# A change to a kernel

A Trainium2 kernel in Tile for eight cores. Each change is traced through the code before it is run; then its result is given, and at the end why.

## The inputs

From the reference program:

~~~python
kernel_name = 'mk_adj_preln_d2_adj_r2_16781a'
_drawn_inputs = setup_float32
def setup_float32(seed: int=0):
    np.random.seed(seed)
    _w = jnp.asarray
    def _rec_inputs():
        import jax
        import jax.numpy as jnp
        _gk = jax.random.key(0)
        x = -0.0002928 + 1 * jax.random.normal(jax.random.fold_in(_gk, 1), (4096, 256), jnp.float32)
        _a = jax.random.bernoulli(jax.random.fold_in(_gk, 2), 0.000976562, (4096, 4096))
        _af = _a.astype(jnp.float32)
        adj = _af
        return (x, adj)
    x, adj = _rec_inputs()
    def _L0_gnn_setup():
        import jax, jax.numpy as jnp
        import numpy as np
        N = 4096
        D_IN = 256
        D_OUT = 256
        NEG_BIG = -9000000000000000.0
        key = jax.random.key(0)
        kx, ka, kw, kb, kn, ke = jax.random.split(key, 6)
        x = jax.random.normal(kx, (N, D_IN), dtype=jnp.float32)
        adj = (jax.random.uniform(ka, (N, N)) > 0.9).astype(jnp.float32)
        stdv = 1.0 / np.sqrt(D_OUT)
        weight = jax.random.uniform(kw, (D_IN, D_OUT), minval=-stdv, maxval=stdv, dtype=jnp.float32)
        bias = jax.random.uniform(kb, (D_OUT,), minval=-stdv, maxval=stdv, dtype=jnp.float32)
        node_w = jax.random.uniform(kn, (D_IN, 1), minval=-1.0, maxval=1.0, dtype=jnp.float32)
        stdv_e = 1.0 / np.sqrt(D_IN)
        edge_w = jax.random.uniform(ke, (D_IN, D_IN), minval=-stdv_e, maxval=stdv_e, dtype=jnp.float32)
        return {'x': x, 'adj': adj, 'weight': weight, 'bias': bias, 'node_w': node_w, 'edge_w': edge_w}
    _L0_gnn_all = _L0_gnn_setup()
    _L0_gnn_in = {k: v for k, v in _L0_gnn_all.items() if k in ('weight', 'bias', 'node_w', 'edge_w')}
    del _L0_gnn_all
    def _L1_gnn_setup():
        import jax, jax.numpy as jnp
        import numpy as np
        N = 4096
        DIN = 256
        DOUT = 256
        key = jax.random.key(0)
        k1, k2, k3 = jax.random.split(key, 3)
        H_in = jax.random.normal(k1, (N, DIN), dtype=jnp.float32)
        u = jax.random.uniform(k2, (N, N), dtype=jnp.float32)
        upper = (u < 0.005).astype(jnp.float32)
        upper = jnp.triu(upper, k=1)
        A = upper + upper.T
        limit = np.sqrt(6.0 / (DIN + DOUT)).astype(np.float32)
        W = jax.random.uniform(k3, (DIN, DOUT), dtype=jnp.float32, minval=-limit, maxval=limit)
        return {'H_in': H_in, 'A': A, 'W': W}
    _L1_gnn_all = _L1_gnn_setup()
    _L1_gnn_in = {k: v for k, v in _L1_gnn_all.items() if k in ('W',)}
    del _L1_gnn_all
    return {'x': x, 'adj': adj, 'L0_gnn_weight': _L0_gnn_in['weight'], 'L0_gnn_bias': _L0_gnn_in['bias'], 'L0_gnn_node_w': _L0_gnn_in['node_w'], 'L0_gnn_edge_w': _L0_gnn_in['edge_w'], 'L1_gnn_W': _L1_gnn_in['W']}
def setup_float32(seed=0):
    import zlib
    import numpy as np
    out = dict(_drawn_inputs(seed))
    spreads = {}
    factors = {'L0_gnn_weight': 8.0, 'L0_gnn_node_w': 8.0, 'L0_gnn_edge_w': 8.0}
    for name, (base, spread) in spreads.items():
        noise = np.random.default_rng([zlib.crc32(name.encode()), seed]).standard_normal(out[name].shape)
        drawn = base * np.exp(spread * noise) if base else spread * noise
        out[name] = jnp.asarray(drawn.astype(out[name].dtype))
    for name, factor in factors.items():
        out[name] = (out[name] * factor).astype(out[name].dtype)
    return out
def setup_inputs():
    return {k: jnp.asarray(v).astype(jnp.bfloat16) for k, v in setup_float32(0).items()}
~~~

## The kernel

This version passes the check below.

~~~python
from contextlib import ExitStack
import concourse.bass as bass
from concourse import mybir
from concourse import masks
from concourse.libnrt import CoreAddress, get_dma_mask_from_physical
from concourse.replica_groups import logical_to_physical_core_id
F32 = mybir.dt.float32
BF = mybir.dt.bfloat16
ALU = mybir.AluOpType
ACT = mybir.ActivationFunctionType
AX = mybir.AxisListType
RG = [list(range(8))]
NEG = -9000000000000000.0
EPS = 1e-5
R8 = ("core_a", "core_b", "hbm")
def input_shard_spec():
    return {"adj": (R8, None), "x": (R8, None)}
def kernel(tc, ins, outs):
    with ExitStack() as es:
        _body(tc, ins, outs, es)
def _body(tc, ins, outs, es):
    nc = tc.nc
    adj, x = ins["adj"], ins["x"]
    W0, B0 = ins["L0_gnn_weight"], ins["L0_gnn_bias"]
    NW, EW, W1 = ins["L0_gnn_node_w"], ins["L0_gnn_edge_w"], ins["L1_gnn_W"]
    out = outs[0]
    V, S, T, G, SP = nc.vector, nc.scalar, nc.tensor, nc.gpsimd, nc.sync
    sb = es.enter_context(tc.sbuf_pool(name="sb", bufs=1))
    wk = es.enter_context(tc.sbuf_pool(name="wk", bufs=2))
    pse = es.enter_context(tc.psum_pool(name="pe", bufs=2))
    pst = es.enter_context(tc.psum_pool(name="pt", bufs=2))
    pso = es.enter_context(tc.psum_pool(name="po", bufs=1))
    psm = es.enter_context(tc.psum_pool(name="pm", bufs=1))
    es.enter_context(tc.manual_schedule())
    def sync_after(late, early, why):
        tc.add_manual_dep(late.ins, early.ins.name,
                          mybir.DependencyInfo(mybir.DependencyClass.Sync, mybir.DependencyReason.DATA), reason=why)
    xs = sb.tile([128, 4, 256], BF, name="xs")
    xv = x[:, :].rearrange("(t p) d -> p t d", p=128)
    SP.dma_start(out=xs[:, 0:1, :], in_=xv[:, 0:1, :])
    ew = sb.tile([128, 2, 256], BF, name="ew")
    SP.dma_start(out=xs[:, 1:2, :], in_=xv[:, 1:2, :])
    SP.dma_start(out=ew[:], in_=EW[:, :].rearrange("(a p) d -> p a d", p=128))
    SP.dma_start(out=xs[:, 2:4, :], in_=xv[:, 2:4, :])
    adjn = [sb.tile([128, 4096], BF, name=f"adjn{t}") for t in range(4)]
    SP.dma_start(out=adjn[0][:], in_=adj[0:128, :])
    nwb = sb.tile([128, 256], BF, name="nwb")
    bb = sb.tile([128, 256], BF, name="bb")
    w0 = sb.tile([128, 2, 256], BF, name="w0")
    w1 = sb.tile([128, 2, 256], BF, name="w1")
    SP.dma_start(out=nwb[:], in_=NW[:, 0:1].rearrange("d o -> o d").broadcast_to([128, 256]))
    nc.scalar.preload_act_table_set("natural_log_exp_and_others")
    ident = sb.tile([128, 128], BF, name="ident")
    masks.make_identity(nc, ident[:])
    identf = sb.tile([128, 128], F32, name="identf")
    V.tensor_copy(identf[:], ident[:])
    onesf = sb.tile([128, 128], F32, name="onesf")
    V.memset(onesf[:], 1.0)
    epst = sb.tile([128, 1], F32, name="epst")
    V.memset(epst[:], EPS)
    hT = [sb.tile([128, 8, 256], BF, name=f"hT{t}", tag=f"hT{t}") for t in range(4)]
    hN = [sb.tile([128, 8, 256], BF, name=f"hN{t}") for t in range(4)]
    la = sb.tile([128, 8, 4], F32, name="la")
    lg = sb.tile([128, 4], F32, name="lg")
    mv1 = sb.tile([128, 4, 2], F32, name="mv1")
    r1 = sb.tile([128, 4], F32, name="r1")
    b1 = sb.tile([128, 4], F32, name="b1")
    hb = sb.tile([128, 4, 256], BF, name="hb")
    hn = sb.tile([128, 4, 256], BF, name="hn")
    hTo = sb.tile([128, 4, 256], BF, name="hTo")
    qT = sb.tile([128, 2, 512], BF, name="qT")
    mm = sb.tile([128, 2, 256], BF, name="mm")
    et = sb.tile([128, 2, 256], BF, name="et")
    sts = {}
    def stats(t):
        sts[t] = wk.tile([128, 6], F32, name="st")
        V.bn_stats(sts[t][:], xs[:, t, :])
    def aggr(t):
        V.bn_aggr(mv1[:, t, :], sts[t][:])
    def rstd(a, b):
        S.activation(r1[:, a:b], mv1[:, a:b, 1], ACT.Ln, bias=epst[:])
        S.activation(r1[:, a:b], r1[:, a:b], ACT.Exp, scale=-0.5)
    def norm(t):
        V.scalar_tensor_tensor(b1[:, t:t + 1], mv1[:, t, 0:1], -1.0, r1[:, t:t + 1], ALU.mult, ALU.mult)
        V.tensor_scalar(hn[:, t, :], xs[:, t, :], r1[:, t:t + 1], b1[:, t:t + 1], ALU.mult, ALU.add)
    tps = {}
    def transp(t):
        tps[t] = pst.tile([128, 2, 128], BF, name="tp", tag="pt")
        for kh in range(2):
            T.transpose(tps[t][:, kh, :], hn[:, t, kh * 128:(kh + 1) * 128], ident[:])
    evs = {}
    def evac_h(t):
        src = tps[t][:].rearrange("p a b -> p (a b)")
        if t == 3:
            evs[t] = S.activation(hTo[:, t, :], src, ACT.Relu)
        else:
            evs[t] = V.tensor_scalar(hTo[:, t, :], src, 0.0, None, ALU.max)
    def relu_h(t):
        S.activation(hb[:, t, :], xs[:, t, :], ACT.Relu, bias=b1[:, t:t + 1], scale=r1[:, t:t + 1])
    qps = {}
    def q_mm(a, b):
        qp = psm.tile([128, 2, 128], F32, name="qp", tag="pm")
        n = (b - a) * 128
        for k2 in range(2):
            for kh in range(2):
                T.matmul(qp[:, k2, :n], lhsT=mm[:, kh, k2 * 128:(k2 + 1) * 128],
                         rhs=hTo[:, a:b, kh * 128:(kh + 1) * 128], start=(kh == 0), stop=(kh == 1))
        qps[a] = qp
    def q_ev(a, b):
        S.copy(qT[:, :, a * 128:b * 128], qps[a][:, :, :(b - a) * 128])
    cc0 = tc.collective(replica_groups=RG, shared_outs=[d[:] for d in hT + hN] + [la[:]], sems=9)
    cc = cc0.__enter__()
    waits = []
    def send(c, dst, src, sem):
        waits.append((dst, sem, c.remote_dma_broadcast_einops(dst[:], src, remote_sem=sem, repeat="R p f -> S p R f")))
    def settle(c):
        for dst, sem, inc in waits:
            c.wait_inc(sem, inc, acquire=[dst[:]])
        waits.clear()
    wz = sb.tile([128, 512], BF, name="wz")
    V.memset(wz[:], 0.0)
    warm = pse.tile([128, 2, 512], F32, name="warm", tag="e")
    for k in range(6):
        T.matmul(warm[:, k % 2, :], lhsT=wz[:, 0:128], rhs=wz[:], start=True, stop=True)
    stats(0)
    aggr(0)
    rstd(0, 1)
    stats(1)
    norm(0)
    transp(0)
    aggr(1)
    rstd(1, 2)
    stats(2)
    aggr(2)
    evac_h(0)
    send(cc, hT[0], hTo[:, 0, :], cc.sems[0])
    etp = pst.tile([128, 2, 2, 128], BF, name="etp", tag="pt")
    for kh in range(2):
        for nh in range(2):
            T.transpose(etp[:, nh, kh, :], ew[:, kh, nh * 128:(nh + 1) * 128], ident[:])
    S.copy(et[:], etp[:].rearrange("p a b c -> p a (b c)"))
    mp = pse.tile([128, 2, 256], F32, name="mp", tag="e")
    for kh in range(2):
        for nh in range(2):
            T.matmul(mp[:, kh, :], lhsT=et[:, nh, kh * 128:(kh + 1) * 128], rhs=et[:, nh, :], start=(nh == 0), stop=(nh == 1))
    norm(1)
    transp(1)
    stats(3)
    aggr(3)
    S.copy(mm[:], mp[:])
    rstd(2, 4)
    evac_h(1)
    send(cc, hT[1], hTo[:, 1, :], cc.sems[1])
    q_mm(0, 1)
    norm(2)
    transp(2)
    q_ev(0, 1)
    norm(3)
    evac_h(2)
    send(cc, hT[2], hTo[:, 2, :], cc.sems[2])
    def send_n(t, gate):
        send(cc, hN[t], hb[:, t, :], cc.sems[4 + t])
        sync_after(cc.last_trigger, gate, "hN order")
    jks = []
    def LOGIT(t):
        jk = wk.tile([128, 256], F32, name="jk", bufs=4)
        G.tensor_tensor(jk[:], hfs[t][:], nwb[:], ALU.mult)
        jks.append(jk)
    def LOGSUM(t):
        S.activation(jks[t][:], jks[t][:], ACT.Copy, accum_out=lg[:, t:t + 1])
    adjT = sb.tile([128, 32, 512], BF, name="adjT")
    x1 = sb.tile([128, 4, 256], F32, name="x1")
    gb = sb.tile([128, 4, 256], BF, name="gb")
    dinv = sb.tile([128, 4], F32, name="dinv")
    deg4 = sb.tile([128, 4, 4], F32, name="deg4")
    deg1 = sb.tile([128, 4], F32, name="deg1")
    na = sb.tile([128, 4], F32, name="na")
    gA = [sb.tile([128, 8, 256], BF, name=f"gA{t}") for t in range(4)]
    ngm = sb.tile([128, 1], F32, name="ngm")
    cms = [sb.tile([128, 4], F32, name=f"cm{t}") for t in range(4)]
    nmxs = [sb.tile([128, 1], F32, name=f"nmx{t}") for t in range(4)]
    pss = [sb.tile([128, 4], F32, name=f"ps{t}") for t in range(4)]
    scs = [sb.tile([128, 1], F32, name=f"sc{t}") for t in range(4)]
    xbs = [sb.tile([128, 256], F32, name=f"xb{t}") for t in range(4)]
    def pview(ap, c):
        return ap.rearrange("p (r t q) -> p t r q", r=8, t=4)[:, c]
    def r8(ap):
        return ap.rearrange("p (r q) -> p r q", r=8)
    nms, eps_, ems, pbs, pts, ptts, ops, ups = {}, {}, {}, {}, {}, {}, {}, {}
    def NM(n):
        t, c = divmod(n, 4)
        nms[n] = wk.tile([128, 1024], BF, name="nm", bufs=3)
        V.tensor_scalar(r8(nms[n][:]), pview(adjn[t][:], c), 0.0, NEG, ALU.is_le, ALU.mult)
    last_e = {}
    def E(n, between=None):
        t, c = divmod(n, 4)
        ep = eps_[n] = pse.tile([128, 2, 512], F32, name="ep", tag="e")
        for hh in range(2):
            if hh and between:
                between()
            for kh in range(2):
                last_e[n] = T.matmul(ep[:, hh, :], lhsT=qT[:, kh, t * 128:(t + 1) * 128],
                         rhs=hT[c][:, 4 * hh:4 * hh + 4, kh * 128:(kh + 1) * 128], start=(kh == 0), stop=(kh == 1))
    def MSK(n):
        t, c = divmod(n, 4)
        ems[n] = wk.tile([128, 1024], F32, name="em", bufs=6)
        V.tensor_tensor_reduce(ems[n][:], eps_[n][:].rearrange("p a b -> p (a b)"), nms[n][:],
                               1.0, -3.0e38, ALU.add, ALU.max, cms[t][:, c:c + 1])
        if c == 3:
            V.tensor_reduce(nmxs[t][:], cms[t][:], axis=AX.X, op=ALU.max, negate=True)
    def EXP(n):
        t, c = divmod(n, 4)
        pbs[n] = wk.tile([128, 1024], BF, name="pb", bufs=5)
        S.activation(pbs[n][:], ems[n][:], ACT.Exp, bias=nmxs[t][:], accum_out=pss[t][:, c:c + 1])
    def MUL(n):
        t, c = divmod(n, 4)
        (G if n in (2, 3, 5, 7, 9) else V).tensor_tensor(r8(pbs[n][:]), r8(pbs[n][:]), pview(adjn[t][:], c), ALU.mult)
    def PT(n):
        pts[n] = pst.tile([128, 8, 128], BF, name="ptp", tag="pt")
        for r in range(8):
            T.transpose(pts[n][:, r, :], pbs[n][:, r * 128:(r + 1) * 128], ident[:])
    def DPT(n):
        ptts[n] = wk.tile([128, 8, 128], BF, name="ptt", bufs=5)
        SP.dma_start_transpose(out=ptts[n][:], in_=pbs[n][:])
    def EVM(n):
        t, c = divmod(n, 4)
        ptts[n] = wk.tile([128, 8, 128], BF, name="ptt", bufs=5)
        V.tensor_tensor(ptts[n][:], pts[n][:], adjT[:].rearrange("p (r t) i -> p t r i", t=4)[:, c, :, t * 128:(t + 1) * 128], ALU.mult)
    def EV(n, eng):
        ptts[n] = wk.tile([128, 8, 128], BF, name="ptt", bufs=5)
        if eng == 0:
            S.copy(ptts[n][:], pts[n][:])
        else:
            V.tensor_copy(ptts[n][:], pts[n][:])
    def PV(n):
        t, c = divmod(n, 4)
        if c == 0:
            ops[t] = pso.tile([128, 2, 128], F32, name="op")
        for dh in range(2):
            for r in range(8):
                T.matmul(ops[t][:, dh, :], lhsT=hN[c][:, r, dh * 128:(dh + 1) * 128], rhs=ptts[n][:, r, :],
                         start=(c == 0 and r == 0 and dh == 0), stop=(c == 3 and r == 7 and dh == 1))
    def DEG(n):
        t, c = divmod(n, 4)
        dj = wk.tile([128, 1024], BF, name="dj", bufs=1)
        if t >= 2:
            V.tensor_scalar(dj[:], adjn[t][:, c * 1024:(c + 1) * 1024], 1.0, 0.0, ALU.mult, ALU.add, accum_out=deg4[:, t, c:c + 1])
            return
        S.activation(dj[:], adjn[t][:, c * 1024:(c + 1) * 1024], ACT.Copy, accum_out=deg4[:, t, c:c + 1])
    def SC(t):
        V.reduce_sum(scs[t][:], pss[t][:], axis=AX.X)
        V.reduce_sum(deg1[:, t:t + 1], deg4[:, t, :], axis=AX.X)
        V.reciprocal(scs[t][:], scs[t][:])
        V.tensor_scalar(deg1[:, t:t + 1], deg1[:, t:t + 1], 1.0, None, ALU.add)
        V.tensor_scalar(scs[t][:], scs[t][:], na[:, t:t + 1], None, ALU.mult)
    def XB(t):
        G.tensor_tensor(xbs[t][:], xs[:, t, :], bb[:], ALU.add)
    ots, mvs, r2s, b2s = {}, {}, {}, {}
    def OEV(t):
        ots[t] = wk.tile([128, 2, 128], BF, name="ot")
        V.tensor_copy(ots[t][:], ops[t][:])
    def U(t):
        ups[t] = psm.tile([128, 256], F32, name="up", tag="pm")
        for dh in range(2):
            T.matmul(ups[t][:], lhsT=ots[t][:, dh, :], rhs=w0[:, dh, :], start=(dh == 0), stop=(dh == 1))
    def X1a(t):
        V.scalar_tensor_tensor(x1[:, t, :], ups[t][:], scs[t][:], xbs[t][:], ALU.mult, ALU.add)
    def X1b(t):
        sts[t] = wk.tile([128, 6], F32, name="st")
        V.bn_stats(sts[t][:], x1[:, t, :])
    def X1c(t):
        mvs[t] = wk.tile([128, 2], F32, name="mv2")
        V.bn_aggr(mvs[t][:], sts[t][:])
    def X1d(t):
        r2s[t] = wk.tile([128, 1], F32, name="r2")
        V.tensor_scalar(r2s[t][:], mvs[t][:, 1:2], EPS, deg1[:, t:t + 1], ALU.add, ALU.mult)
    def X1(t):
        X1a(t)
        X1b(t)
        X1c(t)
        X1d(t)
    def LNR(t):
        S.activation(r2s[t][:], r2s[t][:], ACT.Ln)
        S.activation(r2s[t][:], r2s[t][:], ACT.Exp, scale=-0.5)
    def B2(t):
        b2s[t] = wk.tile([128, 1], F32, name="b2")
        V.scalar_tensor_tensor(b2s[t][:], mvs[t][:, 0:1], -1.0, r2s[t][:], ALU.mult, ALU.mult)
    def GR(t):
        S.activation(gb[:, t, :], x1[:, t, :], ACT.Relu, bias=b2s[t][:], scale=r2s[t][:])
    settle(cc)
    def tile3():
        transp(3)
        evac_h(3)
        send(cc, hT[3], hTo[:, 3, :], cc.sems[3])
        settle(cc)
        d1 = SP.dma_start(out=adjn[1][:], in_=adj[128:256, :])
        sync_after(d1, evs[3], "adj1 behind hT")
    E(0, tile3)
    hfs = []
    for t in range(4):
        hfs.append(wk.tile([128, 256], F32, name="hf", bufs=4))
        S.activation(hfs[t][:], xs[:, t, :], ACT.Relu, bias=b1[:, t:t + 1], scale=r1[:, t:t + 1])
    for t in range(4):
        relu_h(t)
    NM(0)
    NM(1)
    MSK(0)
    send_n(0, last_e[0])
    send_n(1, last_e[0])
    for t in range(4):
        LOGIT(t)
    NM(2)
    E(1)
    q_mm(1, 2)
    q_ev(1, 2)
    MSK(1)
    DEG(0)
    NM(3)
    E(2)
    d2 = SP.dma_start(out=adjn[2][:], in_=adj[256:384, :])
    sync_after(d2, last_e[1], "adj2 behind hN1")
    send_n(2, last_e[2])
    send_n(3, last_e[2])
    MSK(2)
    DEG(1)
    for t in range(4):
        LOGSUM(t)
    E(3)
    q_mm(2, 3)
    q_ev(2, 3)
    MSK(3)
    DEG(2)
    EXP(0)
    E(4)
    q_mm(3, 4)
    q_ev(3, 4)
    NM(4)
    NM(5)
    MSK(4)
    MUL(0)
    EXP(1)
    send(cc, la, lg[:], cc.sems[8])
    settle(cc)
    cc0.__exit__(None, None, None)
    E(5)
    MSK(5)
    MUL(1)
    DEG(3)
    NM(6)
    NM(7)
    SP.dma_start(out=bb[:], in_=B0[:].rearrange("(o d) -> o d", o=1).broadcast_to([128, 256]))
    SP.dma_start(out=w0[:], in_=W0[:, :].rearrange("(a p) d -> p a d", p=128))
    def adjt(c):
        SP.dma_start_transpose(out=adjT[:, c * 4:(c + 1) * 4, :], in_=adj[:, c * 512:(c + 1) * 512])
    SP.dma_start(out=adjn[3][:], in_=adj[384:512, :])
    SP.dma_start(out=w1[:], in_=W1[:, :].rearrange("(a p) d -> p a d", p=128))
    adjt(0)
    def NODE0():
        lmx = sb.tile([128, 1], F32, name="lmx")
        V.reduce_max(lmx[:], la[:], axis=AX.XY)
        sm = psm.tile([128, 128], F32, name="smt", tag="pm")
        T.transpose(sm[:1, :], lmx[:], identf[:])
        gm = sb.tile([1, 1], F32, name="gm")
        V.reduce_max(gm[:], sm[:1, :], axis=AX.X)
        smb = psm.tile([128, 1], F32, name="smb", tag="pm")
        T.matmul(smb[:], lhsT=onesf[:1, :], rhs=gm[:], start=True, stop=True)
        V.tensor_scalar(ngm[:], smb[:], -1.0, None, ALU.mult)
    def NODE1():
        le = sb.tile([128, 32], F32, name="le")
        ls = sb.tile([128, 1], F32, name="ls")
        S.activation(le[:], la[:].rearrange("p a b -> p (a b)"), ACT.Exp, bias=ngm[:], accum_out=ls[:])
        S.activation(na[:], lg[:], ACT.Exp, bias=ngm[:])
        ssb = psm.tile([128, 1], F32, name="ssb", tag="pm")
        T.matmul(ssb[:], lhsT=onesf[:], rhs=ls[:], start=True, stop=True)
        rs = sb.tile([128, 1], F32, name="rs")
        V.reciprocal(rs[:], ssb[:])
        V.tensor_scalar(na[:], na[:], rs[:], None, ALU.mult)
    yq = []
    fills = [(t, q, dh, r) for t in range(3) for q in range(4) for dh in range(2) for r in range(8)]
    def l1mm(t, q, dh, r, stop=False):
        T.matmul(yq[q][:, dh, :], lhsT=gA[t][:, r, dh * 128:(dh + 1) * 128], rhs=adjT[:, 4 * r + t, q * 128:(q + 1) * 128],
                 start=(t == 0 and r == 0 and dh == 0), stop=stop)
    def L1(k, lim=3):
        if not yq:
            for i in range(2):
                y = pse.tile([128, 2, 512], F32, name="yp", tag="e")
                yq.extend(y[:, j, 0:256].rearrange("p (a b) -> p a b", a=2) for j in range(2))
        for _ in range(k):
            if not fills or fills[0][0] > lim:
                return
            l1mm(*fills.pop(0))
    def L1own(t):
        for dh in range(2):
            T.matmul(yq[t][:, dh, :], lhsT=gb[:, t, dh * 128:(dh + 1) * 128], rhs=ident[:], start=False, stop=False)
    ccg0 = ccg = None
    def sendg(t):
        send(ccg, gA[t], gb[:, t, :], ccg.sems[t])
        settle(ccg)
    dm = range(4, 8)
    pv_at = {n: n + 1 for n in range(16)}
    adjt_at = {4: [], 5: [1], 6: [2], 7: [3, 4, 5, 6, 7]}
    for n in range(17):
        t, c = divmod(n - 5, 4)
        old = t if t in (0, 1) else None
        if n == 4:
            for k in range(4):
                XB(k)
        if n == 9:
            ccg0 = tc.collective(replica_groups=RG, shared_outs=[g[:] for g in gA], sems=4)
            ccg = ccg0.__enter__()
            sendg(0)
        if n + 6 < 16:
            E(n + 6)
        if n == 2:
            NODE0()
        if n == 3:
            NODE1()
        if n < 16 and n not in dm:
            PT(n)
        if c == 0 and old is not None:
            OEV(t)
        if n + 6 < 16:
            MSK(n + 6)
        for m in range(16):
            if pv_at[m] == n:
                PV(m)
        if n >= 12:
            L1(16 if n < 13 else 24, 0 if n < 14 else 1)
        if c == 0 and old is not None:
            U(t)
        if n == 14:
            U(2)
        if n + 2 < 16:
            EXP(n + 2)
        if c == 2 and old is not None:
            X1d(t)
            LNR(t)
        if c == 3 and old is not None:
            GR(t)
            if n >= 9:
                sendg(t)
        if n < 12 and n not in dm:
            EV(n, 0 if n in (1, 3, 8, 9) else 1)
        x1t = t if c == 1 and old is not None else None
        if x1t is not None:
            X1a(t)
        if n + 8 < 16:
            NM(n + 8)
        if x1t is not None:
            X1b(t)
        if n + 2 < 12:
            MUL(n + 2)
            if n + 2 in dm:
                DPT(n + 2)
                for a in adjt_at[n + 2]:
                    adjt(a)
        if x1t is not None:
            X1c(t)
        if c == 0 and old is not None:
            SC(t)
        if c == 2 and old is not None:
            B2(t)
        if n + 4 < 8:
            DEG(n + 4)
        for k in {9: [8], 10: [9, 10], 11: [11, 12], 12: [13], 13: [14], 14: [15]}.get(n, []):
            DEG(k)
        if 12 <= n < 16:
            EVM(n)
        if n == 12:
            SC(2)
        if n == 13:
            OEV(2)
        if n == 14:
            X1(2)
            LNR(2)
        if n == 15:
            B2(2)
            GR(2)
            sendg(2)
            SC(3)
    OEV(3)
    U(3)
    X1(3)
    LNR(3)
    B2(3)
    GR(3)
    send(ccg, gA[3], gb[:, 3, :], ccg.sems[3])
    settle(ccg)
    ccg0.__exit__(None, None, None)
    S.activation(dinv[:], deg1[:], ACT.Ln)
    S.activation(dinv[:], dinv[:], ACT.Exp, scale=-0.5)
    fills.sort(key=lambda f: f[1])
    def L1q(q):
        k = len([f for f in fills if f[1] == q])
        L1(k)
        L1own(q)
    oA = hT
    cco0 = tc.collective(replica_groups=RG, shared_outs=[o[:] for o in oA], sems=4)
    cco = cco0.__enter__()
    ov = out[:, :].rearrange("(r t p) d -> t p r d", r=8, p=128)
    def last(q):
        for dh in range(2):
            for r in range(8):
                l1mm(3, q, dh, r, stop=(dh == 1 and r == 7))
    yts, zps, zs = {}, {}, {}
    def YT(q):
        yts[q] = wk.tile([128, 2, 128], BF, name="yt")
        V.tensor_copy(yts[q][:], yq[q])
    def ZP(q):
        zps[q] = (psm if q % 2 else pso).tile([128, 256], F32, name="zp", tag="pm" if q % 2 else "op")
        for dh in range(2):
            T.matmul(zps[q][:], lhsT=yts[q][:, dh, :], rhs=w1[:, dh, :], start=(dh == 0), stop=(dh == 1))
    def ZO(q):
        z = wk.tile([128, 256], F32, name="z")
        V.scalar_tensor_tensor(z[:], zps[q][:], dinv[:, q:q + 1], x1[:, q, :], ALU.mult, ALU.add)
        V.tensor_tensor(oA[q][:, 0, :], z[:], x1[:, q, :], ALU.max)
    def OUT():
        for arm in tc.SwitchCoreId([mybir.EngineType.Pool, mybir.EngineType.SP]):
            node, chip = arm.node_id_4, arm.logical - arm.logical % 8
            phys = [logical_to_physical_core_id(chip + r, node) for r in range(8)]
            me, to = arm.logical % 8, CoreAddress.from_physical(phys[0])
            if me:
                for q in range(4):
                    cco.remote_dma(oA[q][:, me, :], oA[q][:, 0, :], remote_sem=cco.sems[q], pid=to.pnc, routing_id=to.rid,
                                   dma_engine_mask=get_dma_mask_from_physical(phys[me], phys[0]))
            else:
                cco.wait_entry_barrier(synchronizes=[])
                n_inc = sum(get_dma_mask_from_physical(p, phys[0]).bit_count() for p in phys[1:])
                for q in range(4):
                    cco.wait_inc(cco.sems[q], n_inc, acquire=[oA[q][:, 1:8, :]])
                    SP.dma_start(out=ov[q], in_=oA[q][:])
    L1q(0)
    L1(60)
    last(0)
    YT(0)
    L1q(1)
    last(1)
    ZP(0)
    YT(1)
    ZO(0)
    L1q(2)
    last(2)
    ZP(1)
    YT(2)
    ZO(1)
    L1q(3)
    last(3)
    ZP(2)
    YT(3)
    ZO(2)
    ZP(3)
    ZO(3)
    OUT()
    cco0.__exit__(None, None, None)
~~~

## The check

Each version is built for the chip and then run in the instruction-level simulator with its race detector on. The run must end, and the outputs must be finite and agree with the reference within bounds. A version can fail by a data race, a semaphore race, a deadlock, NaN or inf, wrong values, a read of memory that it has not written, or a refusal by the build. The simulator fills memory that was never written with NaN and refuses most reads of bytes that still belong to an earlier tile. Tile gives a tile its slot at its first write; tiles of one tag take their slots in the order in which the code first writes them, while other ready work may be reordered; a deadlock over slots is found when the kernel is built. The race detector takes semaphore waits and drains, with what follows from them, as order. Queue order serves between TensorE's matmuls and transposes, except in the row-tile case below; on another engine it does not order a compute instruction's write after an earlier compute instruction's read, whatever the distance. It also counts as data races, when nothing orders them, two engines on one PSUM bank and 32-partition quadrant, reads included; two matmuls from different row tiles of one tiling mode into one bank and quadrant; and two Pool instructions in which different Q7 cores both read or both write the same 16 partitions, the cores being counted from each operand's start partition. A wait on an engine's compute instruction covers its earlier compute instructions. Most reads of SBUF or PSUM bytes last written under another tensor's name are refused, padding included.

## Change 1, to the kernel above

~~~diff
--- before.py
+++ after.py
@@ -352,9 +352,9 @@
     SP.dma_start(out=w0[:], in_=W0[:, :].rearrange("(a p) d -> p a d", p=128))
     def adjt(c):
         SP.dma_start_transpose(out=adjT[:, c * 4:(c + 1) * 4, :], in_=adj[:, c * 512:(c + 1) * 512])
+    adjt(0)
     SP.dma_start(out=adjn[3][:], in_=adj[384:512, :])
     SP.dma_start(out=w1[:], in_=W1[:, :].rearrange("(a p) d -> p a d", p=128))
-    adjt(0)
     def NODE0():
         lmx = sb.tile([128, 1], F32, name="lmx")
         V.reduce_max(lmx[:], la[:], axis=AX.XY)
@@ -396,7 +396,7 @@
     def sendg(t):
         send(ccg, gA[t], gb[:, t, :], ccg.sems[t])
         settle(ccg)
-    dm = range(4, 8)
+    dm = range(0)
     pv_at = {n: n + 1 for n in range(16)}
     adjt_at = {4: [], 5: [1], 6: [2], 7: [3, 4, 5, 6, 7]}
     for n in range(17):
@@ -405,10 +405,9 @@
         if n == 4:
             for k in range(4):
                 XB(k)
-        if n == 9:
+        if n == 8:
             ccg0 = tc.collective(replica_groups=RG, shared_outs=[g[:] for g in gA], sems=4)
             ccg = ccg0.__enter__()
-            sendg(0)
         if n + 6 < 16:
             E(n + 6)
         if n == 2:
@@ -437,10 +436,10 @@
             LNR(t)
         if c == 3 and old is not None:
             GR(t)
-            if n >= 9:
+            if n >= 8:
                 sendg(t)
         if n < 12 and n not in dm:
-            EV(n, 0 if n in (1, 3, 8, 9) else 1)
+            EV(n, 0 if n in (1, 3, 5, 6, 7, 8, 9) else 1)
         x1t = t if c == 1 and old is not None else None
         if x1t is not None:
             X1a(t)
@@ -450,9 +449,8 @@
             X1b(t)
         if n + 2 < 12:
             MUL(n + 2)
-            if n + 2 in dm:
-                DPT(n + 2)
-                for a in adjt_at[n + 2]:
+            if n == 0:
+                for a in range(1, 8):
                     adjt(a)
         if x1t is not None:
             X1c(t)
~~~

### Trace

**Step 1. The hunks.**
- `adjt(0)` moves ahead of the `adjn[3]` and `w1` loads on SP. It writes `adjT[:, 0:4, :]`.
- `dm = range(0)`: tiles 4..7 leave `DPT` for `PT` (tag `pt`, PSUM) and `EV` (`ptt`).
- `ccg0` is entered at `n == 8`, no longer at 9, and the separate `sendg(0)` is dropped.
- The gate becomes `if n >= 8: sendg(t)`, touching `gA`, `gb` and `ccg.sems`.
- The engine list of `EV` gains 5, 6, 7 (ScalarE); tile 4 goes to VectorE.
- At `n == 0`, `adjt(1)` to `adjt(7)` are issued on SP.

**Step 2. Is `adjT` still written in full before it is read?** Each `adjt(c)` takes `adj[:, c * 512:(c + 1) * 512]`, 512 rows by 512 columns, to `adjT[:, 4c:4c+4, :]`. Here `adjt(0)` writes slots 0..3 and `range(1, 8)` writes slots 4..31. That makes 32 of 32, each once. The earliest readers are at n = 12: `L1(16 ...)`, whose `l1mm` uses `adjT[:, 4 * r + t, ...]`, and `EVM(12)`. Both come later in the code, so Tile tracks the read after write. The old `adjt_at` is left defined and unread, so nothing is issued twice.

**Step 3. Do the SP transposes meet a hazard?** The source `adj` is only read. The `adjn[3]` load writes another tile, first read by `NM(12)` at n = 4 as a tracked dependence. All remaining transposes are on SP, hence one stream; the two-stream corruption described by the Trainium skill's DMA page needs two. Remote writes are the other partner to keep apart. `cc0.__exit__` stands before `adjt(0)`, with `settle(cc)` before it. The next sends are at n = 8, and Tile serializes transposes against collectives and remote sends. The last transpose is now issued at n = 0, where it was previously at n = 5, so this distance grows in code order.

**Step 4. Does each of tiles 4..7 have exactly one producer of `ptts[n]`?** `if n < 16 and n not in dm: PT(n)` runs for 4..7, then `if n < 12 and n not in dm: EV(n, ...)`. `MUL(n+2)` still runs, but no `DPT`. So n = 4 gives `PT(4)`, then `V.tensor_copy`; n = 5, 6, 7 give `PT` and `S.copy`. `pv_at[n] = n + 1` puts `PV(4)` in trip 5, after `EV(4)`.

Contents: `PT` puts the transpose of `pbs[n][:, r*128:(r+1)*128]` at `[:, r, :]`, the layout that `PV` reads as `ptts[n][:, r, :]`. Tiles 0..3 and 8..11 use that same pairing of blocks with `hN[c][:, r, ...]`. No mask is lost: `MUL` still covers 4..7, and `EVM` covers only 12..15.

**Step 5. Operand legality.** `PT` writes bf16 from bf16 `pbs` and `ident`; 8 × 128 × 2 bytes is 2048, one bank exactly. Each output run has 128 elements, even and starting on a 4-byte boundary, so transpose pairs land correctly as the Trainium skill's PSUM page requires. ScalarE and VectorE may read PSUM in bf16 and write bf16 to SBUF. PSUM totals: `pse` 2 × 2 banks, `pst` 2, `pso` 1, `psm` 1, that is 8. No new tag is made.

**Step 6. Can the `pt` slots deadlock or collide?** There are two slots. `PT(4)` takes that of `PT(2)`, released by `EV(2)` on VectorE in trip 2. `PT(5)` takes that of `PT(3)`, released by `S.copy` in trip 3. `PT(8)` takes that of `PT(6)`, released by the ScalarE copy in trip 6. Every releaser stands earlier in code than the claimant. The two banks are distinct, so `PT(n+1)` writing beside `EV(n)` reading is another bank, and reuse waits for the release.

**Step 7. The `pb` and `ptt` slots.** `pb` has five: `EXP(n+2)` in trip n takes the slot of `pb[n-3]`. For n = 7, `pb[9]` takes `pb[4]`, last read by `PT(4)` in trip 4. For `ptt`, `EV(9)` takes the slot of `ptt[4]`, last read by `PV(4)` in trip 5. `ptt` first writes are now in order 0, 1, ..., 15. These uses close without a backward wait.

**Step 8. Does the extra ScalarE work make a cycle?** Trip 7 on ScalarE: `EXP(9)`, `LNR(0)`, `EV(7)`. `EXP(9)` needs `nmxs[2]`, finished by `MSK(11)` in trip 5. `LNR(0)` needs `X1d(0)` on VectorE, which needs `X1c(0)` in trip 6 and `deg1` from `SC(0)` in trip 5. `X1a(0)` needs `U(0)` in trip 5. `U(0)` follows `PV(4)` on TensorE, which needs `EV(4)` from trip 4. Every edge points backward. Trip 8's `GR(0)` needs `B2(0)` from trip 7, after `LNR(0)`. No cycle appears.

**Step 9. Is each `gA` sent once, inside the collective?** With `divmod(n - 5, 4)`, c = 3 and t in (0, 1) gives n = 8 and n = 12. At n = 8 the collective is entered at the top, then `GR(0)` writes `gb[:, 0, :]` and `sendg(0)` follows. At n = 12 comes `sendg(1)`, at 15 `sendg(2)`, after the loop slot 3. Semaphores 0..3 are used once each, with one `wait_inc` each. `waits` is empty before n = 8, since `settle(cc)` cleared it.

**Step 10. Could the earlier wait hold back GpSimd work that a peer needs?** GpSimd `MUL`s are for tiles 2, 3, 5, 7, 9, issued in trips 0, 1, 3, 5, 7; `XB` is in trip 4. All precede trip 8. A core's send of `gA[0]` needs its own `GR(0)`, and nothing after the wait. Thus no cross-core cycle follows. Which engine carries the wait is in builder code not printed. `fills` first reads `gA[0]` at n = 12, after the acquire in `settle(ccg)`.

**Step 11. Weighing.** No fault was found. The riskiest new access is the ScalarE read of `pts[5..7]` with its two-slot reuse; `pts[n] = pst.tile(...)` is released by `EV(n)` before `PT(n+2)`, which closes it. Second is the earlier `sendg(0)`, closed by entry at the top of trip 8. The remaining doubt is the unprinted collective code. The forecast is a pass.

Verdict before the run: it passes the check (chance of passing: 91 in 100).

### Result

The version passed the check.

## Why change 1 passed

A near version read memory that it had not written, or went out of bounds:

~~~text
concourse.bass_interp.WorkerFailure: Worker process crashed during simulation: 5 (exit code 1), 6 (exit code 1), 7 (exit code 1), 8 (exit code 1)
Worker 5 raised RuntimeError: Attempt to read data for sbuf tensor gb_234 (id: 46) accessed memory that's uninitialized
(The other workers' errors are in this exception's `raised`, and on stderr.)
~~~

From that version to this one:

~~~diff
--- before.py
+++ after.py
@@ -353,7 +353,7 @@
     def adjt(c):
         SP.dma_start_transpose(out=adjT[:, c * 4:(c + 1) * 4, :], in_=adj[:, c * 512:(c + 1) * 512])
+    adjt(0)
     SP.dma_start(out=adjn[3][:], in_=adj[384:512, :])
     SP.dma_start(out=w1[:], in_=W1[:, :].rearrange("(a p) d -> p a d", p=128))
-    adjt(0)
     def NODE0():
         lmx = sb.tile([128, 1], F32, name="lmx")
@@ -409,5 +409,4 @@
             ccg0 = tc.collective(replica_groups=RG, shared_outs=[g[:] for g in gA], sems=4)
             ccg = ccg0.__enter__()
-            sendg(0)
         if n + 6 < 16:
             E(n + 6)
~~~

The change could most easily have broken at the first send of the second collective. `sendg(0)` broadcasts `gb[:, 0, :]`, whose only writer is `GR(0)`. With `divmod(n - 5, 4)`, trip 8 gives t = 0, c = 3, so `GR(0)` runs in the middle of trip 8. The passing version enters `ccg` at the top of that trip and leaves the send to `if n >= 8: sendg(t)`, directly after `GR(t)`. Tile then sees the write before the read, and the send waits for it.

The near version also had `sendg(0)` right after `ccg = ccg0.__enter__()`, at the top of trip 8. There `gb` had no earlier write for a dependence to attach to, so the broadcast read bytes never written. The message says so: tensor `gb_234` "accessed memory that's uninitialized". The deciding rule is the check's own: a read of unwritten memory by a send like this one is refused. The message names no instruction, but the read is that of `gb[:, 0, :]` by this send: every other reader of `gb` stands after the `GR` that writes its slice, and of the two differences only the removed `sendg(0)` touches `gb`. That version would also have sent `gA[0]` twice.

In the starting kernel the same `sendg(0)` stood at `n == 9`, one trip after `GR(0)`, and its gate `n >= 9` kept trip 8 from sending.

On a chip. No chip run of this version is shown, and a pass in the simulator leaves that open.

The trace in hindsight. Step 9 decided it: the collective is entered, `GR(0)` writes `gb[:, 0, :]`, and the one send of `gA[0]` follows. No conclusion of a step proved false. Step 10 took it that some engine carries the wait, in unprinted builder code, and that premise is false: the `wait_inc` used here only declares that the semaphore will gain a count, executes nothing and holds no engine; later accesses to the acquired `gA[t]` wait, the first being `L1` at n = 12. Step 11's remaining doubt over the collective code is settled for the simulator by the pass.

To carry over. When a collective's entry or its first send moves earlier in an unrolled loop, find the trip and the place within it where the sent slice is first written, check that the send comes later in the code, and count that each slice is sent once.
